# A change to a kernel

A Trainium2 kernel in raw Bass. Each change is traced through the code before it is run; then its result is given, and at the end why.

## The inputs

From the reference program:

~~~python
kernel_name = 'mk_xattn_ffn_d1_seqx_r2_69ca5d'
~~~

The reference program's inputs, by name, type and shape:

~~~text
x: float32 [1, 4096, 512]
ctx_768: float32 [1, 3202, 384]
mask_BxS_bf1: bool [1, 4096]
mask_BxS2_bf1: bool [1, 3202]
L0_xattn_Wq: float32 [512, 128]
L0_xattn_Wk: float32 [384, 128]
L0_xattn_Wv: float32 [384, 512]
L0_xattn_W_film_in: float32 [512, 1024]
L0_xattn_b_film_in: float32 [1024]
L0_xattn_W_film_out: float32 [512, 1024]
L0_xattn_b_film_out: float32 [1024]
L0_xattn_g_norm_in: float32 [512]
L0_xattn_b_norm_in: float32 [512]
L0_xattn_g_norm_out: float32 [512]
L0_xattn_b_norm_out: float32 [512]
L0_xattn_g_ffn: float32 [512]
L0_xattn_b_ffn: float32 [512]
L0_xattn_W1: float32 [512, 2048]
L0_xattn_b1: float32 [2048]
L0_xattn_W2: float32 [2048, 512]
L0_xattn_b2: float32 [512]
L0_xattn_log_dt: float32 [512]
L0_xattn_A_re: float32 [512, 64]
L0_xattn_A_im: float32 [512, 64]
L0_xattn_C_re: float32 [512, 64]
L0_xattn_C_im: float32 [512, 64]
L0_xattn_D_skip: float32 [512]
L0_xattn_mod_gate: float32 []
L0_ffn_w1: float32 [2048, 512]
L0_ffn_conv_w: float32 [2048, 1, 3]
L0_ffn_conv_b: float32 [2048]
L0_ffn_w2: float32 [512, 2048]
~~~

## The kernel

This version passes the check below. Parts that the changes do not touch are left out, as marked.

~~~python
import math
from contextlib import ExitStack
import numpy as np
import concourse.bass as bass
from concourse import mybir
F32 = mybir.dt.float32
BF16 = mybir.dt.bfloat16
F32R = mybir.dt.float32r
I32 = mybir.dt.int32
U8 = mybir.dt.uint8
ALU = mybir.AluOpType
ACT = mybir.ActivationFunctionType
AX = mybir.AxisListType
P = 128
T, D = 4096, 512
G, DV = 3202, 384
H, DH = 4, 32
# ... lines 18 to 26 left out
QUAD = 4
EPS = 1e-5
SCALE = 1.0 / math.sqrt(DH)
# ... lines 30 to 36 left out
ROUND = 1.5 * 2 ** 23
# ... lines 38 to 49 left out
def normalise_quad(nc, x, out, stats, mv, rstd, std_wanted, std_ready, turn):
# ... lines 51 to 59 left out
    for k in range(QUAD):
        last = nc.vector.tensor_scalar(out[:, k, :], x[:, k, :], mv[:, k, 0:1], rstd[:, k:k + 1],
                                       ALU.subtract, ALU.mult)
# ... lines 63 to 66 left out
def prepare_attention(nc, sem, const, a, KT, dram):
# ... lines 68 to 72 left out
    with scope:
# ... lines 74 to 93 left out
        with nc.Block() as block:
# ... lines 95 to 141 left out
            def _(dve):
# ... lines 143 to 154 left out
                def copy_queries(m, b):
# ... lines 156 to 159 left out
                    nc.vector.tensor_tensor(qt[:, b, 1], qp[:], qt[:, b, 0].bitcast(F32), ALU.subtract).then_inc(s["q_copied"], 1)
# ... lines 161 to 168 left out
                for q in range(cquads + 1):
                    w = QUAD * P if q < cquads else P + GLAST
                    dve.wait_ge(s["k_high"], q + 1)
                    for h in range(H):
                        high, low, src = key_rows(h)
                        last = nc.vector.tensor_tensor(KT[low, h // 2, q * BANK:q * BANK + w], kp[src, 0:w],
                                                       KT[high, h // 2, q * BANK:q * BANK + w].bitcast(F32), ALU.subtract)
# ... lines 176 to 233 left out
def attention(nc, sem, const, a, KT, dram):
    scope, sb, ps = phase_scope(nc)
    ident, ones = const["ident"], const["ones"]
    with scope:
# ... lines 238 to 247 left out
        count = sb("count", [P, H])
# ... lines 249 to 282 left out
        with nc.Block() as block:
# ... lines 284 to 298 left out
            def _(pool):
                nc.gpsimd.memset(expected[:], float(G - 2 * TOP)).then_inc(s["expected_set"], 1)
                def turn(n, b):
                    pool.wait_ge(s["lden_ready"], n + 1)
                    nc.gpsimd.tensor_tensor(ebias[:, b, :], nmax[:], lden[:], ALU.subtract).then_inc(s["ebias_ready"], 1)
# ... lines 304 to 322 left out
            def _(dve):
                dve.wait_ge(s["mask_in"], 32)
                nc.vector.tensor_scalar(hidden[:], mask8, 1.0, None, ALU.subtract)
# ... lines 326 to 414 left out
            def _(act):
# ... lines 416 to 430 left out
                def count_kept(n, b, h):
# ... lines 432 to 434 left out
                    nc.scalar.activation(signs, S[:, b, h, :], ACT.Sign, bias=below[:, h:h + 1],
                                         accum_out=count[:, h:h + 1]).then_inc(s["counted"], 1)
                def sums_of_exps(n, b):
# ... lines 438 to 440 left out
                    for h in range(H):
                        nc.scalar.activation(etop[:, h, :], tops[:, b, h, :], ACT.Exp, bias=nmax[:, h:h + 1], scale=SCALE,
                                             accum_out=den[:, h:h + 1])
                    act.drain()
                    nc.scalar.activation(lden[:], den[:], ACT.Ln, scale=float(H)).then_inc(s["lden_ready"], 1)
                def probabilities(n, b, h):
# ... lines 447 to 449 left out
                    nc.scalar.activation(E[:, h % 2, :], S[:, b, h, :], ACT.Exp, bias=ebias[:, b, h:h + 1],
                                         scale=SCALE).then_inc(s["e_ready"], 1)
# ... lines 452 to 461 left out
                def copy_context(n):
# ... lines 463 to 466 left out
                    nc.scalar.activation(u[:], up[:, 0:DV], ACT.Copy, scale=tmask[:, bass.ds(n, 1)]).then_inc(s["u_copied"], 1)
# ... lines 468 to 538 left out
            def _(pe):
# ... lines 540 to 555 left out
                def flags(n):
                    pe.wait_ge(s["counted"], H * (n + 1))
                    nc.tensor.matmul(fp[0:1, 0:H], lhsT=ones[:, 0:1], rhs=expected[:], start=True, stop=False)
                    nc.tensor.matmul(fp[0:1, 0:H], lhsT=ones[:, 0:1], rhs=count[:], start=False, stop=True).then_inc(s["flags_done"], 1)
# ... lines 560 to 630 left out
def modulate(nc, sem, const, a, wf, fb, X, dram):
    scope, sb, ps = phase_scope(nc)
    with scope:
# ... lines 634 to 656 left out
        with nc.Block() as block:
# ... lines 658 to 669 left out
            def _(pool):
# ... lines 671 to 680 left out
                def low_x(m, b):
                    pool.wait_ge(s["xm_high"], 2 * m + b + 1)
                    nc.gpsimd.tensor_tensor(xm_parts[:, b, 1], xm[:, b], xm_parts[:, b, 0].bitcast(F32), ALU.subtract).then_inc(s["xm_split"], 1)
# ... lines 684 to 693 left out
            def _(dve):
                dve.sem_inc(s["xt_read"], 2)
                def normalise(m, b):
# ... lines 697 to 704 left out
                    nc.vector.tensor_scalar(xn[:, b], xt[:, b], mv[:, 0:1], rstd[:, 0:1], ALU.subtract, ALU.mult).then_inc(s["normed"], 1)
# ... lines 706 to 708 left out
                    nc.vector.tensor_tensor(uT[:, b, 1], tp[b][:], uT[:, b, 0].bitcast(F32), ALU.subtract).then_inc(s["uT_ready"], 1)
# ... lines 710 to 725 left out
                nc.vector.tensor_tensor(wf_parts[:, 1], wf[:], wf_parts[:, 0].bitcast(F32), ALU.subtract).then_inc(s["wf_split"], 1)
# ... lines 727 to 735 left out
            def _(act):
# ... lines 737 to 749 left out
                def copy_x(m, b):
# ... lines 751 to 753 left out
                    nc.scalar.activation(x_by_channel[:, :, bass.ds(n, 1)], rp[b][:].unsqueeze(2), ACT.Copy).then_inc(s["X_ready"], 1)
# ... lines 755 to 815 left out
CHUNKS = TILES
# ... lines 817 to 819 left out
def layer_weights(nc, sem, const, a, W, root, wf, fb, X, mean, dram):
    scope, sb, ps = phase_scope(nc)
    SLICES = HID // BANK
    FC = HID // P
    PIECES = 4
    with scope:
# ... lines 826 to 863 left out
        with nc.Block() as block:
            @block.sync
            def _(sp):
                for j, name in enumerate(names):
                    sp.dma_start(raw[:, j], a[name].rearrange("(c p) n -> p c n", p=P)).then_inc(s["in"], 16)
                sp.dma_start(ldt[:], a["log_dt"].unsqueeze(0)).then_inc(s["in"], 16)
# ... lines 870 to 879 left out
                sp.dma_start(bias[:], a["b1"].unsqueeze(0)).then_inc(s["bias_in"], 16)
# ... lines 881 to 897 left out
                sp.dma_start(dram["b1"].unsqueeze(0), bias[:]).then_inc(s["bias_stored"], 16)
# ... lines 899 to 910 left out
            def _(pool):
                nc.gpsimd.memset(minus_round[:], -ROUND)
# ... lines 913 to 920 left out
                for k in range(PIECES):
                    nc.gpsimd.tensor_scalar(piece(0, k), piece(0, k), inverse[:, 0:1], ROUND, ALU.mult, ALU.add)
                pool.drain()
                for k in range(PIECES):
                    nc.gpsimd.tensor_scalar(piece(0, k), piece(0, k), ROUND - 1.0, ROUND + 1.0, ALU.max, ALU.min).then_inc(s["next_rounded0"], 1)
# ... lines 926 to 987 left out
            def _(act):
# ... lines 989 to 997 left out
                def copy(side):
                    for j, (c, half) in enumerate(products):
                        act.wait_ge(s["multiplied"], len(products) * side + j + 1)
                        nc.scalar.activation(wf[:, c, half * D:(half + 1) * D], mp[j % 2][:], ACT.Copy,
                                             scale=gate[:, 0:1]).then_inc(s["copied"], 1)
# ... lines 1003 to 1025 left out
            def _(dve):
# ... lines 1027 to 1030 left out
                def exp(out, x):
# ... lines 1032 to 1034 left out
                    then(v.tensor_scalar(tt, x, LOG2E, ROUND, ALU.mult, ALU.add))
                    then(v.tensor_scalar(tt, tt, ROUND, None, ALU.subtract))
# ... lines 1037 to 1044 left out
                def sin_cos():
                    x, tt, r, p, z, m, o = (wide[n][:] for n in ("x", "t", "r", "p", "z", "m", "o"))
                    sin, cos, b1, b2 = (wide[n][:] for n in ("sin", "cos", "b1", "b2"))
                    then(v.tensor_scalar(tt, x, 2.0 / math.pi, ROUND, ALU.mult, ALU.add))
                    then(v.tensor_scalar(tt, tt, ROUND, None, ALU.subtract))
                    then(v.scalar_tensor_tensor(r, tt, -HALF_PI[0], x, ALU.mult, ALU.add),
                         v.tensor_scalar(m, tt, 0.25, -0.375, ALU.mult, ALU.add))
                    then(v.scalar_tensor_tensor(r, tt, -HALF_PI[1], r, ALU.mult, ALU.add),
                         v.tensor_scalar(o, m, ROUND, ROUND, ALU.add, ALU.subtract))
# ... lines 1054 to 1056 left out
                    then(v.tensor_scalar(p, z, SIN_TERMS[0], None, ALU.mult), v.tensor_scalar(cos, z, COS_TERMS[0], None, ALU.mult),
                         v.tensor_scalar(b1, o, ROUND, ROUND, ALU.add, ALU.subtract))
# ... lines 1059 to 1065 left out
                    then(v.scalar_tensor_tensor(b1, o, 1.0, sin, ALU.subtract, ALU.mult), v.tensor_tensor(b2, o, cos, ALU.mult),
                         v.scalar_tensor_tensor(p, o, 1.0, cos, ALU.subtract, ALU.mult), v.tensor_tensor(z, o, sin, ALU.mult),
                         v.tensor_scalar(x, m, 1.5, -2.0, ALU.is_ge, ALU.mult),
                         v.tensor_scalar(tt, m, 1.5, None, ALU.subtract))
                    then(v.tensor_tensor(b2, b2, b1, ALU.subtract), v.tensor_tensor(z, z, p, ALU.subtract),
                         v.scalar_tensor_tensor(tt, tt, -1.0, tt, ALU.mult, ALU.max))
                    then(v.tensor_scalar(tt, tt, 1.0, 2.0, ALU.is_ge, ALU.mult))
                    then(v.scalar_tensor_tensor(sin, x, 1.0, b2, ALU.add, ALU.mult),
                         v.scalar_tensor_tensor(cos, tt, 1.0, z, ALU.subtract, ALU.mult))
# ... lines 1075 to 1086 left out
                exp(dt.unsqueeze(1), dt.unsqueeze(1))
# ... lines 1088 to 1098 left out
                for level in range(1, LEVELS):
                    re, im = W[:, level - 1, 0], W[:, level - 1, 1]
                    then(v.tensor_tensor(t[0][:], re, im, ALU.subtract), v.tensor_tensor(t[1][:], re, im, ALU.add))
# ... lines 1102 to 1107 left out
                then(v.tensor_scalar(t[0][:], wr, 1.0, None, ALU.subtract))
# ... lines 1109 to 1111 left out
                then(v.tensor_tensor(t[1][:], t[1][:], t[2][:], ALU.subtract), v.tensor_tensor(t[3][:], t[3][:], t[4][:], ALU.add),
# ... lines 1113 to 1116 left out
                then(v.tensor_tensor(t[0][:], t[0][:], t[2][:], ALU.add), v.tensor_tensor(t[4][:], t[4][:], t[6][:], ALU.subtract))
# ... lines 1118 to 1131 left out
                then(v.tensor_tensor(t[0][:], t[0][:], ki, ALU.mult), v.scalar_tensor_tensor(t[3][:], t[3][:], 1.0, big, ALU.subtract, ALU.mult))
                then(v.scalar_tensor_tensor(t[1][:], t[0][:], -1.0, t[0][:], ALU.mult, ALU.max), v.tensor_tensor(t[2][:], t[4][:], big, ALU.mult),
                     v.tensor_tensor(t[5][:], t[4][:], t[0][:], ALU.mult), v.scalar_tensor_tensor(t[3][:], t[4][:], 1.0, t[3][:], ALU.subtract, ALU.mult))
                then(v.scalar_tensor_tensor(t[1][:], t[4][:], 1.0, t[1][:], ALU.subtract, ALU.mult))
                then(v.tensor_tensor(root[:, 0], t[2][:], t[1][:], ALU.subtract), v.tensor_tensor(root[:, 1], t[5][:], t[3][:], ALU.subtract))
                for k in range(PIECES):
                    v.tensor_scalar(piece(1, k), piece(1, k), inverse[:, 1:2], ROUND, ALU.mult, ALU.add)
                dve.drain()
                for k in range(PIECES):
                    v.tensor_scalar(piece(1, k), piece(1, k), ROUND - 1.0, ROUND + 1.0, ALU.max, ALU.min).then_inc(s["next_rounded1"], 1)
                for f in range(FC):
# ... lines 1143 to 1146 left out
                    v.tensor_scalar(turned_w2[:, f // 4 % 2, f % 4, :], turned_bank(FC + f), ROUND, None, ALU.subtract).then_inc(s["next_copied1"], 1)
                dve.wait_ge(s["next_copied1"], FC)
def s4d(nc, sem, const, a, W, root, X, dram):
# ... lines 1150 to 1154 left out
    SIDE = P // CHUNKS
# ... lines 1156 to 1160 left out
    BLOCK = POWERS
    BLOCKS = CHUNKS // BLOCK
    BOTH = 2 * GP
    with scope:
# ... lines 1165 to 1197 left out
        with nc.Block() as block:
            @block.sync
            def _(sp):
# ... lines 1201 to 1207 left out
                def load(g, j):
# ... lines 1209 to 1212 left out
                    rows = dram["K"][g, first:first + SIDE, :]
                    skewed = bass.AP(tensor=rows.tensor, offset=rows.offset, ap=[[1, P], [KROW, SIDE], [1, P]])
# ... lines 1215 to 1234 left out
            def _(pool):
# ... lines 1236 to 1263 left out
                for left, right, out in ((once, once, powers[:, 0]), (powers[:, 0], once, powers[:, 1]), (powers[:, 0], powers[:, 0], powers[:, 2])):
# ... lines 1265 to 1268 left out
                    for part, op in ((0, ALU.subtract), (1, ALU.add)):
# ... lines 1270 to 1279 left out
            def _(dve):
                v = nc.vector
                def table(g):
                    b = g % RING
                    at = pairs(g)
                    def products(level, first, w, slot):
                        for part in range(2):
                            v.tensor_tensor(M[:, slot, part, :, :, 0:w], Q[:, b, :, :, first:first + w],
                                            W[:, level, part, at].unsqueeze(1).unsqueeze(3).broadcast_to([P, 2, GP, w]), ALU.mult)
                    def sums(to, w, slot):
                        v.tensor_tensor(Q[:, b, 0, :, to:to + w], M[:, slot, 0, 0, :, 0:w], M[:, slot, 1, 1, :, 0:w], ALU.subtract)
# ... lines 1291 to 1311 left out
                def carry(G):
                    blocks = S[:, G % 2, :, 0:CHUNKS, :].rearrange("p s (b j) n -> p s b j n", j=BLOCK)
                    def products(to, power, source, count):
                        for part in range(2):
                            v.tensor_tensor(to[:, part], source[:, part].unsqueeze(1).broadcast_to([P, 2, count, BOTH]),
                                            turn[:, power - 1, part].unsqueeze(2).broadcast_to([P, 2, count, BOTH]), ALU.mult)
                    def room(slot, count):
                        at = slot * 2 * 2 * BLOCKS * BOTH
                        return R[:, at:at + 4 * count * BOTH].rearrange("p (s o b n) -> p s o b n", s=2, o=2, n=BOTH)
# ... lines 1321 to 1323 left out
                    r = room(0, BLOCKS)
                    for j in range(1, BLOCK):
                        products(r, 1, blocks[:, :, :, j - 1, :], BLOCKS)
# ... lines 1327 to 1332 left out
                    for k in range(1, BLOCKS):
                        v.tensor_tensor(r, blocks[:, :, k - 1, BLOCK - 1, :].unsqueeze(2).broadcast_to([P, 2, 2, BOTH]), turn[:, BLOCK - 1], ALU.mult)
# ... lines 1335 to 1339 left out
                    r = [room(slot, BLOCKS - 1) for slot in range(2)]
                    ends = blocks[:, :, 0:BLOCKS - 1, BLOCK - 1, :]
                    def add(j):
                        return v.tensor_tensor(blocks[:, :, 1:BLOCKS, j, :], blocks[:, :, 1:BLOCKS, j, :], r[j % 2][:, 0], ALU.add)
                    products(r[0], 1, ends, BLOCKS - 1)
                    products(r[1], 2, ends, BLOCKS - 1)
# ... lines 1346 to 1352 left out
                    products(r[0], 3, ends, BLOCKS - 1)
# ... lines 1354 to 1367 left out
            def _(act):
# ... lines 1369 to 1374 left out
                def copy_states(g, k):
                    act.wait_ge(s["U_turned"], UG * g + k + 1)
                    first = GP * (g % 2) + UP * k
                    for part in range(2):
                        last = nc.scalar.activation(S[:, g // 2 % 2, part, 1:CHUNKS + 1, first:first + UP].rearrange("p c (q k) -> p q k c", k=SIDE),
                                                    stp[:, :, part].rearrange("p q (k c) -> p q k c", k=SIDE), ACT.Copy,
                                                    scale=-1.0 if part else 1.0)
# ... lines 1382 to 1515 left out
def feed_forward(nc, sem, const, a, qstep, dram):
    scope, sb, ps = phase_scope(nc)
    QUADS = TILES // QUAD
    FC = HID // P
# ... lines 1520 to 1522 left out
    with scope:
# ... lines 1524 to 1531 left out
        rows = {n: sb("ff_" + n, [P, D]) for n in ("b2", "g_norm_out", "b_norm_out")}
# ... lines 1533 to 1556 left out
        s = {n: sem("ff_" + n) for n in (
# ... lines 1558 to 1561 left out
            "sum_wanted", "sum_ready", "h_ready", "h_turned", "hT_high", "hT_low", "hidden", "gelu_done", "low_ready", "second_done", "acc_read",
# ... lines 1563 to 1566 left out
        with nc.Block() as block:
            @block.sync
            def _(sp):
# ... lines 1570 to 1616 left out
                def load_low2(F):
                    sp.wait_ge(s["second_done"], F - RING + 1)
# ... lines 1619 to 1631 left out
                for n in rows:
                    sp.dma_start(rows[n][:], a[n].partition_broadcast(P)).then_inc(s["rows_in"], 16)
# ... lines 1634 to 1665 left out
            def _(pool):
# ... lines 1667 to 1678 left out
                def bias(g):
                    for k in range(QUAD):
                        pool.wait_ge(s["h_ready"], QUAD * g + k + 1)
                        last = nc.gpsimd.tensor_tensor(xt[:, g % RING, k], xt[:, g % RING, k], rows["b2"][:], ALU.add)
                    last.then_inc(s["biased"], 1)
                def back(g):
                    pool.wait_ge(s["x_in"], 16 * (g + 1))
                    nc.gpsimd.tensor_tensor(x[:], x[:], rows["b_norm_out"][:].unsqueeze(1).broadcast_to([P, QUAD, D]), ALU.add)
                    for k in range(QUAD):
                        at = xt[:, g % RING, k]
                        pool.wait_ge(s["out_normed"], QUAD * g + k + 1)
                        nc.gpsimd.tensor_tensor(at, at, rows["g_norm_out"][:], ALU.mult)
# ... lines 1691 to 1704 left out
            def _(dve):
                def low_u(g, k):
                    dve.wait_ge(s["uT_high"], QUAD * g + k + 1)
                    nc.vector.tensor_tensor(uT[:, 1], fl[0][:, 0:DV].rearrange("p (c t) -> p c t", t=P), uT[:, 0].bitcast(F32),
                                            ALU.subtract).then_inc(s["uT_low"], 1)
# ... lines 1710 to 1732 left out
                def normalise_sum(g):
                    inverse_root("sum", g)
                    for k in range(QUAD):
# ... lines 1736 to 1738 left out
                        nc.vector.tensor_scalar(h[:, k % 2], xt[:, g % RING, k], mv["sum"][:, k, 0:1], rstd["sum"][:, k:k + 1],
                                                ALU.subtract, ALU.mult).then_inc(s["h_ready"], 1)
                def low_h(g, k):
                    dve.wait_ge(s["hT_high"], QUAD * g + k + 1)
                    nc.vector.tensor_tensor(hT[:, 1, :, k * P:(k + 1) * P], fl[k % 2][:].rearrange("p (c t) -> p c t", t=P),
                                            hT[:, 0, :, k * P:(k + 1) * P].bitcast(F32), ALU.subtract).then_inc(s["hT_low"], 1)
                def add_hidden(g):
                    dve.wait_ge(s["second_done"], FC * (g + 1))
# ... lines 1747 to 1755 left out
                def normalise_out(g):
                    inverse_root("out", g)
                    for k in range(QUAD):
                        nc.vector.tensor_scalar(xt[:, g % RING, k], xt[:, g % RING, k], mv["out"][:, k, 0:1], rstd["out"][:, k:k + 1],
                                                ALU.subtract, ALU.mult).then_inc(s["out_normed"], 1)
# ... lines 1761 to 1765 left out
                def normalise_x(g):
                    inverse_root("x", g)
                    for k in range(QUAD):
                        last = nc.vector.tensor_scalar(xt[:, g % RING, k], x[:, k], mv["x"][:, k, 0:1], rstd["x"][:, k:k + 1], ALU.subtract, ALU.mult)
# ... lines 1770 to 1781 left out
                def round_x(g):
                    for k in range(QUAD):
                        nc.vector.tensor_scalar(xt[:, g % RING, k], xt[:, g % RING, k], steps[:, k:k + 1], ROUND, ALU.mult, ALU.add)
                    dve.drain()
                def quantise_x(g):
                    for k in range(QUAD):
                        if g:
                            dve.wait_ge(s["q_turned"], QUAD * (g - 1) + k + 1)
                        last = nc.vector.tensor_scalar(q[:, k], xt[:, g % RING, k], ROUND, None, ALU.subtract).then_inc(s["q_ready"], 1)
                    dve.drain()
                    dve.sem_inc(s["xt_free"], 1)
                def split1(f):
# ... lines 1794 to 1797 left out
                    for c in range(DC):
                        last = nc.vector.scalar_tensor_tensor(w1_low[:, f % RING, c, :], raw1[f % 2][:, c, :], gain[:, c:c + 1],
                                                              W1[:, c, f * P:(f + 1) * P].bitcast(F32), ALU.mult, ALU.subtract)
                    last.then_inc(s["split1"], 1)
                def split2(f):
                    if f >= RING:
                        dve.wait_ge(s["second_done"], f - RING + 1)
                        dve.wait_ge(s[f"w2_stored{f % RING}"], 16 * (f // RING))
                    dve.wait_ge(s["high2"], f + 1)
                    nc.vector.tensor_tensor(w2_low[:, f % RING], raw2[f % 2], W2[:, f, :].bitcast(F32), ALU.subtract).then_inc(s["split2"], 1)
                def low_gelu(F):
                    dve.wait_ge(s["gelu_done"], F + 1)
                    nc.vector.tensor_tensor(gelu[:, 1, F % RING], whole[:, F % 2], gelu[:, 0, F % RING].bitcast(F32),
                                            ALU.subtract).then_inc(s["low_ready"], 1)
# ... lines 1812 to 1849 left out
                nc.vector.tensor_tensor(wf[:, 1], whole_wf, wf[:, 0].bitcast(F32), ALU.subtract).then_inc(s["wf_split"], 1)
# ... lines 1851 to 1871 left out
            def _(act):
# ... lines 1873 to 1895 left out
                def high1(f):
                    act.wait_ge(s[f"raw1_in{f % 2}"], 16 * (f // 2 + 1))
                    for c in range(DC):
                        last = nc.scalar.activation(W1[:, c, f * P:(f + 1) * P], raw1[f % 2][:, c, :], ACT.Copy, scale=gain[:, c:c + 1])
# ... lines 1900 to 1903 left out
                def turn(g):
                    for f in range(FC):
# ... lines 1906 to 1910 left out
                        if F >= RING:
                            act.wait_ge(s["second_done"], F - RING + 1)
# ... lines 1913 to 1946 left out
            def _(pe):
# ... lines 1948 to 2004 left out
                def second(F):
# ... lines 2006 to 2018 left out
                    last.then_inc(s["second_done"], 1)
                def turn(g):
                    for f in range(FC):
                        F = FC * g + f
                        first(F)
                        if f >= 2:
                            second(F - 2)
                        if g + 1 < QUADS:
                            if f in TURN_U:
                                turn_u(g + 1, TURN_U.index(f))
                            if f in FILM:
                                film(g + 1, FILM.index(f))
                        if g and f in TURN_Q:
                            turn_q(g - 1, TURN_Q.index(f))
                    if g + 1 < QUADS:
                        turn_h(g + 1, 0)
                        turn_h(g + 1, 1)
                    second(FC * g + FC - 2)
                    if g + 1 < QUADS:
                        turn_h(g + 1, 2)
                        turn_h(g + 1, 3)
                    second(FC * g + FC - 1)
                pe.wait_ge(s["wf_split"], 1)
                for k in range(QUAD):
                    turn_u(0, k)
                    film(0, k)
                for k in range(QUAD):
                    if k < 2:
                        pe.wait_ge(s["film_read"], QUAD)
                    turn_h(0, k)
                for g in range(QUADS):
                    turn(g)
                for k in range(QUAD):
                    turn_q(QUADS - 1, k)
def row_steps(nc, sem, const, W1q, W2q, mean, qstep, rowstep, dram):
    scope, sb, ps = phase_scope(nc)
    with scope:
        every = sb("rs_every", [P, P])
        diag = sb("rs_diag", [P, 2, QUAD, P])
        rp = [ps(f"rs_rp{k}", [P, BANK]) for k in range(2)]
        s = {n: sem("rs_" + n) for n in ("weights_in", "diag_ready", "spread", "rows_copied")}
        with nc.Block() as block:
            @block.sync
            def _(sp):
                sp.dma_start(W1q[:], dram["w1q"][:, :, :]).then_inc(s["weights_in"], 16)
                sp.dma_start(W2q[:], dram["w2q"][:, :, :]).then_inc(s["weights_in"], 16)
                sp.wait_ge(s["weights_in"], 32)
            @block.vector
            def _(dve):
                nc.vector.memset(every[:], 1.0)
                nc.vector.memset(rowstep[:, 0:1], 0.0)
                nc.vector.memset(rowstep[:, T + 1:T + 2], 0.0)
                for q in range(TILES // QUAD):
                    if q >= 2:
                        dve.wait_ge(s["spread"], q - 1)
                    for k in range(QUAD):
                        n = QUAD * q + k
                        last = nc.vector.tensor_scalar(diag[:, q % 2, k, :], const["ident"][:], qstep[:, n:n + 1], None, ALU.mult)
                    last.then_inc(s["diag_ready"], 1)
            @block.tensor
            def _(pe):
                for q in range(TILES // QUAD):
                    pe.wait_ge(s["diag_ready"], q + 1)
                    if q >= 2:
                        pe.wait_ge(s["rows_copied"], q - 1)
                    nc.tensor.matmul(rp[q % 2][:], lhsT=every[:], rhs=diag[:, q % 2].rearrange("p k t -> p (k t)"),
                                     start=True, stop=True).then_inc(s["spread"], 1)
            @block.scalar
            def _(act):
                for q in range(TILES // QUAD):
                    act.wait_ge(s["spread"], q + 1)
                    nc.scalar.activation(rowstep[:, 1 + q * BANK:1 + (q + 1) * BANK], rp[q % 2][:], ACT.Copy,
                                         scale=mean[:, 0:1]).then_inc(s["rows_copied"], 1)
                act.wait_ge(s["rows_copied"], TILES // QUAD)
def bit_feed_forward(nc, sem, const, a, W1q, W2q, mean, rowstep, dram, out):
    scope, sb, ps = phase_scope(nc)
    FC = HID // P
    JC = FC // 2
    ROWS = 114
    STEP = QUAD * ROWS
    BLOCKS = -(-T // STEP)
# ... lines 2100 to 2105 stand in the diff
        qin = sb("bf_qin", [P, 2, DC, STEP + 2], BF16)
        x2 = sb("bf_x2", [P, 2, QUAD, D])
        conv = sb("bf_conv", [P, DEEP, 2, STEP])
        g = sb("bf_silu", [P, 2, FC, STEP])
        gq = sb("bf_gq", [P, 2, FC, STEP], BF16)
        size = sb("bf_size", [P, DEEP, 2, STEP])
        high = sb("bf_high", [P, 2, STEP])
        top = sb("bf_top", [P, STEP])
        most = sb("bf_most", [P, QUAD])
        step = sb("bf_step", [P, QUAD])
        undo = sb("bf_undo", [P, 4, QUAD])
        diag = sb("bf_diag", [P, STEP])
        every = sb("bf_every", [P, P])
        scale = sb("bf_scale", [P, 2, STEP])
        hp = [ps(f"bf_hp{k}", [P, 2, BANK]) for k in range(RING)]
        op = ps("bf_op", [P, BANK])
        mp = ps("bf_mp", [P, QUAD, P])
        step_rows = mp.rearrange("p k d -> p (k d)")
        s = {n: sem("bf_" + n) for n in (
            "taps_in", "q_in0", "q_in1", "x_in0", "x_in1", "set", "first_done", "dequantised", "tapped0", "tapped", "silu_done", "sized", "raised", "top_done",
            "top_turned", "steps_ready", "steps_spread", "scale_ready", "scaled", "quantised", "second_done", "y_ready",
            "stored0", "stored1")}
        def rows(n):
            return min(STEP, T - STEP * n) // QUAD
        def tokens(n):
            return slice(STEP * n, STEP * n + QUAD * rows(n))
        def part(n, j):
            return g[:, n % 2, 2 * j:2 * j + 2, 0:QUAD * rows(n)]
        with nc.Block() as block:
            @block.sync
            def _(sp):
                def load(n):
                    if n >= 2:
                        sp.wait_ge(s["first_done"], JC * (n - 1))
                    sp.dma_start(qin[:, n % 2, :, 0:QUAD * rows(n) + 2],
                                 dram["qT"][:, :, STEP * n:STEP * n + QUAD * rows(n) + 2]).then_inc(s[f"q_in{n % 2}"], 16)
                def load_x(n):
                    if n >= 2:
                        sp.wait_ge(s[f"stored{n % 2}"], 16 * (n // 2))
                    sp.dma_start(x2[0:rows(n), n % 2], dram["x2"][tokens(n), :].rearrange("(k p) d -> p k d", k=QUAD)).then_inc(s[f"x_in{n % 2}"], 16)
                def store(n):
                    sp.wait_ge(s["y_ready"], QUAD * (n + 1))
                    sp.dma_start(out[tokens(n), :].rearrange("(k p) d -> p k d", k=QUAD), x2[0:rows(n), n % 2]).then_inc(s[f"stored{n % 2}"], 16)
                load(0)
                sp.dma_start(taps[:], a["conv_w"].rearrange("(f p) o k -> p f (o k)", p=P), allow_slow_non_contiguous=True).then_inc(s["taps_in"], 16)
                sp.dma_start(tap_bias[:], a["conv_b"].rearrange("(f p) -> p f", p=P), allow_slow_non_contiguous=True).then_inc(s["taps_in"], 16)
                load(1)
                load_x(0)
                load_x(1)
                for n in range(2, BLOCKS + 2):
                    if n < BLOCKS:
                        load(n)
                    if n >= 4:
                        store(n - 4)
                        if n - 2 < BLOCKS:
                            load_x(n - 2)
                for n in range(BLOCKS - 2, BLOCKS):
                    store(n)
                for b in range(2):
                    sp.wait_ge(s[f"stored{b}"], 16 * ((BLOCKS + 1 - b) // 2))
            @block.gpsimd
            def _(pool):
                nc.gpsimd.memset(every[:], 1.0).then_inc(s["set"], 1)
                def scaling(n, j):
                    nc.gpsimd.tensor_tensor(part(n, j), part(n, j), scale[:, n % 2, 0:QUAD * rows(n)].unsqueeze(1).broadcast_to([P, 2, QUAD * rows(n)]),
                                            ALU.mult).then_inc(s["scaled"], 1)
                def quantise(n, j):
                    pool.wait_ge(s["scaled"], JC * n + j + 1)
                    if n >= 2:
                        pool.wait_ge(s["second_done"], QUAD * (n - 1))
                    nc.gpsimd.tensor_scalar(gq[:, n % 2, 2 * j:2 * j + 2, 0:QUAD * rows(n)], part(n, j), ROUND, ROUND,
# ... lines 2177 to 2185 stand in the diff
            def _(dve):
                v = nc.vector
                def dequantise(n, j):
                    w = QUAD * rows(n) + 2
                    at = hp[(JC * n + j) % RING][:, :, 0:w]
                    dve.wait_ge(s["first_done"], JC * n + j + 1)
                    v.tensor_tensor(at, at, rowstep[:, STEP * n:STEP * n + w].unsqueeze(1).broadcast_to([P, 2, w]), ALU.mult).then_inc(s["dequantised"], 1)
                def add_taps(n, j):
                    w = QUAD * rows(n)
                    dve.wait_ge(s["tapped0"], JC * n + j + 1)
                    for k in range(1, 3):
                        dve.drain()
                        for e in range(2):
                            f = 2 * j + e
                            to = conv[:, j % DEEP, e, 0:w]
                            last = v.scalar_tensor_tensor(to, hp[(JC * n + j) % RING][:, e, k:k + w], taps[:, f, k:k + 1], to, ALU.mult, ALU.add)
                    last.then_inc(s["tapped"], 1)
                def raise_high(n, j):
                    w = QUAD * rows(n)
                    dve.drain()
                    dve.wait_ge(s["sized"], JC * n + j + 1)
                    if j == 1:
                        v.tensor_tensor(high[:, :, 0:w], size[:, 0, :, 0:w], size[:, 1, :, 0:w], ALU.max).then_inc(s["raised"], 2)
                    elif j:
                        v.tensor_tensor(high[:, :, 0:w], size[:, j % DEEP, :, 0:w], high[:, :, 0:w], ALU.max).then_inc(s["raised"], 1)
                    if j == JC - 1:
                        dve.drain()
                        v.tensor_tensor(top[:, 0:w], high[:, 0, 0:w], high[:, 1, 0:w], ALU.max).then_inc(s["top_done"], 1)
                def steps(n):
                    r = rows(n)
                    dve.wait_ge(s["top_turned"], n + 1)
                    v.tensor_reduce(most[0:r], mp[0:r], AX.X, ALU.max)
                    dve.drain()
                    v.tensor_scalar(most[0:r], most[0:r], LEAST, None, ALU.max)
                    dve.drain()
                    v.reciprocal(step[0:r], most[0:r])
                    v.tensor_scalar(undo[0:r, n % 4], most[0:r], mean[0:r, 1:2], 1.0 / LEVEL, ALU.mult, ALU.mult)
                    dve.drain()
                    v.tensor_scalar(step[0:r], step[0:r], LEVEL, None, ALU.mult)
                    dve.drain()
                    for k in range(QUAD):
                        last = v.tensor_scalar(diag[0:r, r * k:r * (k + 1)], const["ident"][0:r, 0:r], step[0:r, k:k + 1], None, ALU.mult)
                    last.then_inc(s["steps_ready"], 1)
                def finish(n, k):
                    r = rows(n)
                    if k == 0:
                        dve.wait_ge(s[f"x_in{n % 2}"], 16 * (n // 2 + 1))
# ... lines 2233 to 2238 stand in the diff
                    for j in range(JC):
                        if j > LAG and 2 <= n <= BLOCKS + 1:
                            finish(n - 2, j - LAG - 1)
                        if j == 0 and n >= 3:
                            finish(n - 3, QUAD - 1)
                        if n < BLOCKS:
                            if j + 1 < JC:
                                dequantise(n, j + 1)
                            elif n + 1 < BLOCKS:
                                dequantise(n + 1, 0)
                            add_taps(n, j)
                        if j and n < BLOCKS:
                            raise_high(n, j - 1)
                        if j == 0 and 1 <= n <= BLOCKS:
# ... lines 2253 to 2258 stand in the diff
                act.wait_ge(s["set"], 1)
                def first_tap(n, j):
                    w = QUAD * rows(n)
                    if JC * n + j >= DEEP:
                        act.wait_ge(s["silu_done"], JC * n + j - DEEP + 1)
                    act.wait_ge(s["dequantised"], JC * n + j + 1)
                    for e in range(2):
                        f = 2 * j + e
                        last = nc.scalar.activation(conv[:, j % DEEP, e, 0:w], hp[(JC * n + j) % RING][:, e, 0:w], ACT.Identity, bias=tap_bias[:, f:f + 1],
                                                    scale=taps[:, f, 0:1])
                    last.then_inc(s["tapped0"], 1)
                def silu(n, j):
                    act.wait_ge(s["tapped"], JC * n + j + 1)
                    if n >= 2:
                        act.wait_ge(s["quantised"], JC * (n - 2) + j + 1)
                    nc.scalar.activation(part(n, j), conv[:, j % DEEP, :, 0:QUAD * rows(n)], ACT.Silu).then_inc(s["silu_done"], 1)
                def copy_scale(n):
                    act.wait_ge(s["steps_spread"], n + 1)
                    if n >= 2:
                        act.wait_ge(s["scaled"], JC * (n - 1))
                    nc.scalar.activation(scale[:, n % 2, 0:QUAD * rows(n)], step_rows[:, 0:QUAD * rows(n)], ACT.Copy).then_inc(s["scale_ready"], 1)
                def measure(n, j):
                    act.wait_ge(s["silu_done"], JC * n + j + 1)
                    if JC * n + j >= DEEP:
                        act.wait_ge(s["raised"], JC * n + j - DEEP + 1)
                    nc.scalar.activation(size[:, j % DEEP, :, 0:QUAD * rows(n)], part(n, j), ACT.Abs).then_inc(s["sized"], 1)
                first_tap(0, 0)
                for n in range(BLOCKS + 1):
                    for j in range(JC):
                        if n < BLOCKS:
                            if j + 1 < JC:
                                first_tap(n, j + 1)
                            elif n + 1 < BLOCKS:
                                first_tap(n + 1, 0)
                        if j == 0 and n:
                            measure(n - 1, JC - 1)
                        if n < BLOCKS:
                            if j:
                                measure(n, j - 1)
                            silu(n, j)
                        if j == 3 and 1 <= n <= BLOCKS:
                            copy_scale(n - 1)
            @block.tensor
            def _(pe):
                pe.wait_ge(s["set"], 1)
                def first(n, j):
                    w = QUAD * rows(n) + 2
                    if j == 0:
                        pe.wait_ge(s[f"q_in{n % 2}"], 16 * (n // 2 + 1))
                    if JC * n + j >= RING:
                        pe.wait_ge(s["tapped"], JC * n + j - RING + 1)
                    for e in range(2):
                        f = 2 * j + e
                        for c in range(DC):
                            last = nc.tensor.matmul(hp[(JC * n + j) % RING][:, e, 0:w], lhsT=W1q[:, c, f * P:(f + 1) * P], rhs=qin[:, n % 2, c, 0:w],
                                                    start=(c == 0), stop=(c == DC - 1))
                    last.then_inc(s["first_done"], 1)
                def turn_top(n):
                    r = rows(n)
                    pe.wait_ge(s["top_done"], n + 1)
                    if n:
                        pe.wait_ge(s["scale_ready"], n)
                    for k in range(QUAD):
                        last = nc.tensor.transpose(mp[0:r, k, :], top[:, r * k:r * (k + 1)], const["ident"][:])
                    last.then_inc(s["top_turned"], 1)
                def spread_steps(n):
                    r = rows(n)
                    pe.wait_ge(s["steps_ready"], n + 1)
                    nc.tensor.matmul(step_rows[:, 0:QUAD * r], lhsT=every[0:r, :], rhs=diag[0:r, 0:QUAD * r], start=True, stop=True).then_inc(s["steps_spread"], 1)
                def second(n, k):
                    r = rows(n)
                    if k == 0:
                        pe.wait_ge(s["quantised"], JC * (n + 1))
                    if QUAD * n + k:
                        pe.wait_ge(s["y_ready"], QUAD * n + k)
                    for f in range(FC):
                        last = nc.tensor.matmul(op[0:r, :], lhsT=gq[:, n % 2, f, r * k:r * (k + 1)], rhs=W2q[:, f, :], start=(f == 0), stop=(f == FC - 1))
                    last.then_inc(s["second_done"], 1)
                for n in range(BLOCKS + 2):
                    for j in range(JC):
                        if n < BLOCKS:
                            first(n, j)
                        if j == 1 and 1 <= n <= BLOCKS:
                            turn_top(n - 1)
                        if j == 3 and 1 <= n <= BLOCKS:
                            spread_steps(n - 1)
                        if j >= LAG and n >= 2:
                            second(n - 2, j - LAG)
def xattn_ffn(nc, a, out):
    whole = ExitStack()
    with whole:
        held = []
        def sem(name):
            held.append(nc.alloc_semaphore(name=name))
            return held[-1]
        def end_phase():
            nc.clear_and_free_semaphores(held)
            nc.all_engine_barrier()
            held.clear()
        def sb(name, shape, dt=F32):
            return whole.enter_context(nc.sbuf_tensor(name, shape, dt))
        dram = {
            "xt": nc.dram_tensor("scratch_xt", (T, D), F32).ap(),
            "qt": nc.dram_tensor("scratch_qt", (2, P, T), F32).ap(),
            "u": nc.dram_tensor("scratch_u", (T, DV), F32).ap(),
            "x2": nc.dram_tensor("scratch_x2", (T, D), F32).ap(),
            "qT": nc.dram_tensor("scratch_qT", (P, DC, T + 2), BF16).ap(),
            "wf": nc.dram_tensor("scratch_wf", (P, VC, 2 * D), F32).ap(),
            "fb": nc.dram_tensor("scratch_fb", (P, 2 * D), F32).ap(),
            "b1": nc.dram_tensor("scratch_b1", (HID,), F32).ap(),
            "K": nc.dram_tensor("scratch_K", (D // PART, P, KROW), F32).ap(),
            "y": nc.dram_tensor("scratch_y", (T, D), F32).ap(),
            "w1l": nc.dram_tensor("scratch_w1l", (HID // P, P, D), F32).ap(),
            "w2l": nc.dram_tensor("scratch_w2l", (HID // P, P, D), F32).ap(),
            "w1q": nc.dram_tensor("scratch_w1q", (P, DC, HID), BF16).ap(),
            "w2q": nc.dram_tensor("scratch_w2q", (P, HID // P, D), BF16).ap(),
        }
        const = {"ident": sb("ident", [P, P]), "ones": sb("ones", [P, 1]),
                 "eps": sb("eps", [P, 1]),
                 "ident_bf": sb("ident_bf", [P, P], BF16)}
        ident_made = sem("ident_made")
        with nc.Block() as block:
            @block.gpsimd
            def _(pool):
                nc.gpsimd.memset(const["ident"][:], 0.0)
                nc.gpsimd.memset(const["ones"][:], 1.0)
                nc.gpsimd.memset(const["eps"][:], EPS)
                pool.drain()
                nc.gpsimd.affine_select(out=const["ident"][:], in_=const["ident"][:], compare_op=ALU.not_equal, fill=1.0,
                                        base=0, pattern=[[-1, P]], channel_multiplier=1).then_inc(ident_made, 1)
                pool.wait_ge(ident_made, 1)
                nc.gpsimd.tensor_copy(const["ident_bf"][:], const["ident"][:]).then_inc(ident_made, 1)
                pool.wait_ge(ident_made, 2)
        qstep = sb("qstep", [P, TILES])
        mean = sb("mean", [P, 2])
        keys = ExitStack()
        with keys:
            KT = keys.enter_context(nc.sbuf_tensor("KT", [P, H // 2, G], F32R))
            prepare_attention(nc, sem, const, a, KT, dram)
            end_phase()
            attention(nc, sem, const, a, KT, dram)
            end_phase()
        rows = ExitStack()
        with rows:
            X = rows.enter_context(nc.sbuf_tensor("X", [P, TILES, D], F32))
            layer = ExitStack()
            with layer:
                W = layer.enter_context(nc.sbuf_tensor("W", [P, LEVELS + 1, 2, PAIRS], F32))
                root = layer.enter_context(nc.sbuf_tensor("root", [P, 2, PAIRS], F32))
                film = ExitStack()
                with film:
                    wf = film.enter_context(nc.sbuf_tensor("wf_in", [P, VC, 2 * D], F32))
                    fb = film.enter_context(nc.sbuf_tensor("fb_in", [P, 2 * D], F32))
                    layer_weights(nc, sem, const, a, W, root, wf, fb, X, mean, dram)
                    end_phase()
                    modulate(nc, sem, const, a, wf, fb, X, dram)
# ... lines 2415 to 2448 left out
~~~

## The check

Each version is built for the chip and then run in the instruction-level simulator with its race detector on. The run must end, and the outputs must be finite and agree with the reference within bounds. A version can fail by a data race, a semaphore race, a deadlock, NaN or inf, wrong values, a read of memory that it has not written, or a refusal by the build. The simulator fills memory that was never written with NaN and refuses most reads of bytes that still belong to an earlier tile. The race detector takes semaphore waits and drains, with what follows from them, as order. Queue order serves between TensorE's matmuls and transposes, except in the row-tile case below; on another engine it does not order a compute instruction's write after an earlier compute instruction's read, whatever the distance. It also counts as data races, when nothing orders them, two engines on one PSUM bank and 32-partition quadrant, reads included; two matmuls from different row tiles of one tiling mode into one bank and quadrant; and two Pool instructions in which different Q7 cores both read or both write the same 16 partitions, the cores being counted from each operand's start partition. A wait on an engine's compute instruction covers its earlier compute instructions. Most reads of SBUF or PSUM bytes last written under another tensor's name are refused, padding included.

## Change 1, to the kernel above

~~~diff
--- before.py
+++ after.py
@@ -2100,6 +2100,7 @@
     DEEP = 4
     RING = 3
     LAG = 4
+    SHARED = 2
     with scope:
         taps = sb("bf_taps", [P, FC, 3])
         tap_bias = sb("bf_tap_bias", [P, FC])
@@ -2177,9 +2178,10 @@
                                             ALU.add, ALU.subtract).then_inc(s["quantised"], 1)
                 for n in range(BLOCKS):
                     pool.wait_ge(s["scale_ready"], n + 1)
+                    count = JC if n + 1 < BLOCKS else SHARED
                     scaling(n, 0)
-                    for j in range(JC):
-                        if j + 1 < JC:
+                    for j in range(count):
+                        if j + 1 < count:
                             scaling(n, j + 1)
                         quantise(n, j)
             @block.vector
@@ -2233,6 +2235,13 @@
                     dve.wait_ge(s["second_done"], QUAD * n + k + 1)
                     v.scalar_tensor_tensor(x2[0:r, n % 2, k], op[0:r, :], undo[0:r, n % 4, k:k + 1], x2[0:r, n % 2, k],
                                            ALU.mult, ALU.add).then_inc(s["y_ready"], 1)
+                def quantise_last(n):
+                    dve.wait_ge(s["scale_ready"], n + 1)
+                    for j in range(SHARED, JC):
+                        v.tensor_tensor(part(n, j), part(n, j), scale[:, n % 2, 0:QUAD * rows(n)].unsqueeze(1).broadcast_to([P, 2, QUAD * rows(n)]), ALU.mult)
+                        dve.drain()
+                        v.tensor_scalar(gq[:, n % 2, 2 * j:2 * j + 2, 0:QUAD * rows(n)], part(n, j), ROUND, ROUND,
+                                        ALU.add, ALU.subtract).then_inc(s["quantised"], 1)
                 dve.wait_ge(s["taps_in"], 32)
                 dequantise(0, 0)
                 for n in range(BLOCKS + 3):
@@ -2253,6 +2262,8 @@
                             raise_high(n - 1, JC - 1)
                         if j == 2 and 1 <= n <= BLOCKS:
                             steps(n - 1)
+                        if j == LAG and n == BLOCKS:
+                            quantise_last(n - 1)
             @block.scalar
             def _(act):
                 act.wait_ge(s["taps_in"], 32)
~~~

### Trace

**Step 1. The hunks.**
- Hunk 1 adds the Python constant `SHARED = 2`. No memory is touched.
- Hunk 2 cuts the Pool loop in the last block from `JC` pairs to `count = SHARED`. It touches `g`, `gq`, `scaled` and `quantised`.
- Hunk 3 adds `quantise_last(n)` on the Vector engine. It waits on `scale_ready`, reads `scale`, rewrites `part(n, j)` in `g`, writes `gq`, and increments `quantised`.
- Hunk 4 calls `quantise_last(n - 1)` at `j == LAG and n == BLOCKS`.

**Step 2. Numbers.** `STEP` = 4·114 = 456 and `BLOCKS` = ceil(4096/456) = 9, so blocks run 0..8. `rows(8)` = (4096 − 3648)/4 = 112, a width of 448. The definition of `HID` is left out. However, `second(n - 2, j - LAG)` must run k = 0..3 from j = 4, so `JC` is 8 and `FC` is 16. In blocks 0..7 Pool makes 8 increments each of `scaled` and `quantised`, 64 in total. In block 8 Pool makes 2 of each. The Vector engine adds 6 to `quantised` for j = 2..7, giving 72. `scaled` ends at 66.

**Step 3. Do the totals meet every wait?**
- Pool `quantise(8, j)` waits for `scaled` at 65 and 66, and both scalings are issued.
- `copy_scale(n)` waits for `scaled` at `JC * (n - 1)`, at most 56.
- `silu(n, j)` waits for `quantised` at `JC * (n - 2) + j + 1`, at most 56.
- `second(8, 0)` waits for 72, which needs all 64 + 2 + 6.

No wait is left short.

**Step 4. Can the new wait block in a cycle?** The Vector engine reaches n = 9, j = 4 after `finish(6, 3)` at j = 0, `raise_high(8, 7)`, and `steps(8)` at j = 2. It then waits for `scale_ready` at 9. That comes from ACT's `copy_scale(8)` at its n = 9, j = 3, which needs `steps_spread` at 9 and `scaled` at 56. PE issues `spread_steps(8)` at n = 9, j = 3. Before that it needs `second(6, 3)`, whose wait is `y_ready` ≥ 27, met by `finish(6, 2)` at Vector n = 8, j = 7. Pool reaches 56 scalings without any help from block 8. The chain ends, so there is no deadlock.

**Step 5. Are the new accesses to `g` and `gq` ordered?** Block 8 uses slot 0.
- `part(8, j)` was written by `silu(8, j)` and read by `measure(8, j)` on ACT. `scale_ready` at 9 sits on an ACT instruction later than both, and a wait on it covers earlier ones.
- The earlier Pool accesses of slot 0, from block 6, were waited for by `silu(8, j)` through `quantised`.
- `gq` slot 0 was last read by `second(6, 0..3)`. The Vector engine has waited for `second_done` ≥ 28 in `finish(6, 3)`.
- Pool touches only j = 0, 1 and the Vector engine only j = 2..7, so the writes are disjoint.

No conflict on these bytes.

**Step 6. Same-engine hazards and operand legality.** `v.tensor_tensor(part...)` is followed by `dve.drain()` before `v.tensor_scalar(gq...)` reads it. The next trip writes another `part`. All operands are in SBUF from partition 0, so the different-quadrant hang does not apply. The broadcast operand has the form that Pool's `scaling` uses, and the Vector engine takes two SBUF inputs. The bf16 output goes to SBUF, so the PSUM write rule is not involved. The arithmetic is the same multiply followed by adding and subtracting `ROUND`.

**Step 7. `quantised` now has two incrementing engines. Can an intermediate wait be met by a mixture?** The candidate is `second(7, 0)`: `pe.wait_ge(s["quantised"], JC * (n + 1))`, that is 64. It is meant to be met by Pool's eight increments for block 7. The question is whether the Vector engine's six increments must come after Pool's 64th, or after PE's wait.

From Pool's side, the Vector engine's gate is `scale_ready` ≥ 9. Behind it `copy_scale(8)` waits for `scaled` ≥ 56, which covers Pool's scalings of blocks 0..6 only. `silu(8, 7)` needs `quantised` ≥ 56, again block 6. `finish(6, 3)` rests on `second(6, ·)`, gated at 56. Neither `scale_ready` nor the `top_turned` path asks anything of Pool's block 7.

**Step 8. Is there an order from PE's side?** PE at n = 9 issues `turn_top(8)` at j = 1, `spread_steps(8)` at j = 3, and only then `second(7, 0)` at j = 4. The Vector engine's gate depends on `spread_steps(8)`, which precedes that wait. On the Vector queue, `quantise_last(8)` at n = 9, j = 4 is issued before `finish(7, 0)` at j = 5, the first instruction that would follow `second(7, 0)`. So the six increments are ordered neither after PE's wait for 64 nor after Pool's block-7 increments.

With Pool at 58 (block 7, j = 0 and 1 quantised), the Vector engine's six make 64. `second(7, 0)` would then start while `gq[:, 1]` for j = 2..7 is still unwritten by block 7. Its matmuls would read block 5's values, or race with Pool's writes. The count cannot say which increments made it 64.

**Step 9. Does timing hide it?** Pool's block 7 begins once `scale_ready` is 8, about one block earlier. Pool may well have finished before the Vector engine arrives, which would leave the values right in the simulator. The checker goes by waits and drains, though, not by elapsed time, so the missing order remains on a favourable schedule.

**Step 10. Other waits on `quantised`.** ACT's waits up to 56 precede `copy_scale(8)` on ACT and are complete before the Vector increments. The wait for 72 needs every increment from both engines, so it is unambiguous. Only the 64 is exposed.

**Step 11. Weighing.** Memory order within block 8, totals, legality and progress all close. The fault is the wait for 64 in `second(7, 0)`, which Pool's block-7 increments, or some of them together with the Vector engine's block-8 increments, can meet. The forecast is a semaphore race on `bf_quantised`. The possible data race on `gq[:, 1]` follows from it and ranks after it, because it needs Pool to lag.

Verdict before the run: it fails with a semaphore race (chance of passing: 6 in 100).

### Result

The version failed with a semaphore race.

~~~text
SemaphoreRace: DVE (I-24557) increments semaphore 119:bf_quantised from 64 to 65 and is not ordered after PE (I-26527)'s wait for it >= 64, which can be met by Pool (I-23452) (incremented it to 57), Pool (I-23456) (incremented it to 58), Pool (I-23460) (incremented it to 59), Pool (I-23464) (incremented it to 60), Pool (I-23468) (incremented it to 61), Pool (I-23472) (incremented it to 62), Pool (I-23476) (incremented it to 63), Pool (I-23479) (incremented it to 64) and also by Pool (I-23452) (incremented it to 57), Pool (I-23456) (incremented it to 58), Pool (I-23460) (incremented it to 59), Pool (I-23464) (incremented it to 60), Pool (I-23468) (incremented it to 61), Pool (I-23472) (incremented it to 62), Pool (I-23476) (incremented it to 63) and this update: on hardware the wait may pass after either.
~~~

## Trying a fix

Steps 7 and 8 found it. DVE (I-24557) is the first `quantised` increment of `quantise_last(8)`, PE (I-26527) the wait for 64 in `second(7, 0)`, and the Pool instructions are block 7's eight. A repair must order DVE's increments after Pool's 64th.

~~~diff
--- before.py
+++ after.py
@@ -2238,4 +2238,5 @@
                 def quantise_last(n):
                     dve.wait_ge(s["scale_ready"], n + 1)
+                    dve.wait_ge(s["quantised"], JC * n)
                     for j in range(SHARED, JC):
                         v.tensor_tensor(part(n, j), part(n, j), scale[:, n % 2, 0:QUAD * rows(n)].unsqueeze(1).broadcast_to([P, 2, QUAD * rows(n)]), ALU.mult)
~~~

The wait for 64 precedes all six Vector increments, so they follow every increment that PE's wait for 64 counts. Pool's 65th and 66th follow in Pool's order, and 72 still needs all. The new risk is a deadlock, but Pool's block 7 needs only `scale_ready` 8 and `second_done` 24, both reached without anything that follows `quantise_last(8)`. The block 8 accesses to `g` and `gq` were already ordered, so a pass is expected. Chance of passing: 94 in 100.

The patched version passed the check.

The pass confirms, in the simulator, that the six Vector increments now follow Pool's block 7; the patched version was not run on a chip. The patch cures the fault. "A repair must order" is too strict: order after PE's wait, or a separate semaphore, would also serve. "needs only" omits Pool's own `scaled` waits. The multiplies also wait, so their overlap with Pool's block 7 is given up.

## Why change 1 failed

Before the change Pool alone raised `quantised`, so Pool's own order gave each count its meaning. An increment that a wait did not count is safe when it is ordered after that wait or after the increments counted; the message's "on hardware the wait may pass after either" marks one that is neither. A chip could read `gq[:, 1]` too early. The Trainium skill's page "Trainium Architecture — The Big Picture" supports this: engines run in parallel and synchronize only through semaphores.

The trace in hindsight. The forecast of a semaphore race was right. Steps 7 and 8 decided it, and both hold. Step 2 inferred `JC` = 8 because `HID` is left out; the message's counts from 57 to 64 agree with it. Step 9's remark that Pool may finish first fits the update from 64 to 65. The `gq[:, 1]` race of steps 8 and 11 is closed in the patched version, where the Vector increments wait until Pool has made 64. Its pass also supports steps 4 to 6 on progress and memory order, for the simulator only.

To carry over. When part of a loop moves to another engine but keeps the same counting semaphore, check every earlier threshold still pending, not just the final total: the new increments must be ordered after each such wait or after the increments it counts, or use their own semaphore.
